# A change to a kernel

A Trainium2 kernel in raw Bass. Each change is traced through the code before it is run; then its result is given, and at the end why.

## The inputs

The reference program's inputs, by name, type and shape:

~~~text
x: float32 [4, 1024, 256]
ctx_1024: float32 [4, 77, 256]
L0_ffn_gate_w: float32 [16, 256]
L0_ffn_gate_b: float32 [16]
L0_ffn_We1: float32 [16, 256, 128]
L0_ffn_be1: float32 [16, 128]
L0_ffn_We2: float32 [16, 128, 256]
L0_ffn_be2: float32 [16, 256]
L0_ffn_We3: float32 [16, 256, 128]
L0_ffn_be3: float32 [16, 128]
L0_ffn_ws1: float32 [256, 256]
L0_ffn_bs1: float32 [256]
L0_ffn_ws2: float32 [256, 256]
L0_ffn_bs2: float32 [256]
L0_ffn_ws3: float32 [256, 256]
L0_ffn_bs3: float32 [256]
~~~

## The kernel

This version passes the check below. Parts that the changes do not touch are left out, as marked.

~~~python
import concourse.bass as bass
from concourse import mybir
ALU = mybir.AluOpType
ACT = mybir.ActivationFunctionType
AX = mybir.AxisListType
F32 = mybir.dt.float32
BF16 = mybir.dt.bfloat16
I32 = mybir.dt.int32
P = 128
QUAD = 32
B, S, D = 4, 1024, 256
CTX = 77
KC = D // P
CH = S // QUAD
W = CH + 1
CUT = 16
PARTS = ((0, CUT), (CUT, 40), (40, CTX))
NT = CTX + QUAD - 1
MASK_CUTS = (72, 36, 12, 0)
MASK_HALF = 36
TILES = B * S // P
TOK = B * S
E = 16
G = 4
I = 128
MS = 2
SLOT_TILES = (2 * TOK + E * (P - 1)) // P
SPARE_TILES = 16
RG = TOK + P
ROW = D + 2
WD = D + 2
XW = D + E + 1
XM = D + E
DUMP = 2 * TOK
BIG = 1e30
TINY = 1.2e-38
EPS = 1e-5
ROUND = 1.5 * 2.0 ** 23
GT = 8
LAG = 2
EARLY = 5
CONSTS = 10
def build(nc, x, ctx, gate_w, gate_b, we1, be1, we2, be2, we3, be3, ws1, bs1, ws2, bs2, ws3, bs3, out):
    def sb(name, shape, dt=F32):
        return nc.alloc_sbuf_tensor(name, shape, dt)
    def ps(name, shape, dt=F32):
        return nc.alloc_psum_tensor(name, shape, dt)
    def sem(name):
        return nc.alloc_semaphore(name)
    cost_skew = nc.dram_tensor("cost_skew", (P, NT * W), F32, kind="Internal").ap()
    mask_skew = nc.dram_tensor("mask_skew", (P, NT * CH), BF16, kind="Internal").ap()
    slot_rows = nc.dram_tensor("slot_rows", (E * RG + SPARE_TILES * P, ROW), F32, kind="Internal").ap()
    results = nc.dram_tensor("results", (DUMP, D), F32, kind="Internal").ap()
    top = [(nc.sbuf_base + 63) // 64 * 64]
    def size(shape, dt):
        n = 2 if dt is BF16 else 4
        for k in shape[1:]:
            n *= k
        return (n + 31) // 32 * 32
    def place(name, shape, dt=F32, at=None):
        cursor = top if at is None else at
        off = cursor[0]
        cursor[0] = off + size(shape, dt)
        assert cursor[0] <= nc.sbuf_usable_end, (name, cursor[0])
        return nc.alloc_sbuf_tensor_at(name, shape, dt, offset=off)
# ... lines 66 to 75 left out
    xk = place("xk", [P, TILES, XW])
# ... lines 77 to 88 left out
    before = place("before", [P, P], BF16)
    onesb = place("onesb", [P, P], BF16)
# ... lines 91 to 108 left out
    R = place("R", [P, NT + 1, W])
    m_at = top[0]
    M = place("M", [P, NT, W])
# ... lines 112 to 114 left out
    F = place("F", [P, NT, W])
    v_at = top[0]
    V = place("V", [P, NT + 1, W], BF16)
# ... lines 118 to 120 left out
    A = place("A", [P, NT + 1, W], BF16)
# ... lines 122 to 127 left out
    ctx_parts = place("ctx_parts", [CTX, 3, B, XW], BF16)
# ... lines 129 to 188 left out
    back += [place(f"back{g}", [P, 4, 2, D], at=cursor) for g in range(4, 8)]
    psT = [[ps(f"psT{h}{c}", [P, 4, P]) for c in range(KC)] for h in range(2)]
    psD = [ps(f"psD{h}", [P, 4, P]) for h in range(2)]
    psC = [ps(f"psC{i}", [P, 512]) for i in range(2)]
    psA = [psC[c][:, 0:B * CTX] for c in range(KC)]
    psM = psD[1][:, :, :].rearrange("p a b -> p (a b)")[:, 0:B * CTX]
    psS = psC[0][:, 384:384 + CTX]
    psG = psC[0][:, 464:464 + E]
    psW = psD[0][:, 0, 0:KC * E].rearrange("p (c e) -> p c e", c=KC)
    psQ = psC[1][0:CTX, 0:B * E].rearrange("i (b e) -> i b e", b=B)
    psL = psD[0][:, :, :].rearrange("p a b -> p (a b)").rearrange("p (t e) -> p t e", e=E)
    psR = psD[1][:, :, :].rearrange("p a b -> p (a b)").rearrange("p (t e) -> p t e", e=E)
    psN = psC[0][:, 0:E]
    psB = psC[1][:, 0:D]
    psX = [psD[h][:, 0:2, :].rearrange("p a b -> p (a b)") for h in range(2)]
    psH = [psT[0][h][:, 0:2, :].rearrange("p a b -> p (a b)") for h in range(2)]
    psY = [psT[1][h][:, 0:2, :].rearrange("p a b -> p (a b)") for h in range(2)]
    psZ = [[psT[1][j][:, :, :].rearrange("p a b -> p (a b)") for j in range(2)], [psC[j][:, :] for j in range(2)]]
    def z_bank(g, j):
        return psZ[0 if g < 2 else 1][j]
    w13f = w13[:, :, :, :].rearrange("p c e i -> p (c e i)")
    w2f = w2[:, :, :].rearrange("p e d -> p (e d)")
    b2f = b2[:, :, :].rearrange("p e d -> p (e d)")
    def live(i, c):
        return not isinstance(i, int) or 0 <= 8 * i + c < SLOT_TILES
    def head(i, c):
        return isinstance(i, int) and 8 * i + c < 0
    def load_expert(eng, regs, i, c):
        eng.reg_load(regs[c % 4], etab[0:1, bass.ds(8 * i + c, 1)])
    def expert(eng, regs, c):
        return eng.snap(regs[c % 4], min_val=0, max_val=(E - 1) * WD)
    LOOPS = (SLOT_TILES - 16) // 8
    def pipeline(eng, step):
        for c in range(-1, 15):
            step(0, c)
        with eng.Fori(1, LOOPS + 1) as i:
            for c in range(7, 15):
                step(i, c)
        for c in range(8 * LOOPS + 15, SLOT_TILES + 3):
            step(0, c)
# ... lines 229 to 261 left out
    mask_turned = sem("mask_turned")
    maskT_ready = sem("maskT_ready")
    maskT_act = sem("maskT_act")
    parts_ready = sem("parts_ready")
    x_nat = sem("x_nat")
    gathered = sem("gathered")
    x2_ready = sem("x2_ready")
# ... lines 269 to 280 left out
    x2T_ready = sem("x2T_ready")
# ... lines 282 to 308 left out
    x_gate_ready = sem("x_gate_ready")
# ... lines 310 to 341 left out
    with nc.Block() as block:
        @block.sync
        def _(sp):
# ... lines 345 to 387 left out
            for g in range(4):
                sp.dma_start(xk[:, 8 * g:8 * g + 8, 0:D], xn_dram[:, 8 * g:8 * g + 8, :]).then_inc(x_nat, 16)
            def read_rows(lo, hi):
                for b in range(B):
                    src = bass.AP(tensor=mask_skew.tensor, offset=(b * QUAD * NT + lo) * CH,
                                  ap=[[(NT + 1) * CH, QUAD], [1, (hi - lo) * CH]])
                    sp.dma_start(maskU[QUAD * b:QUAD * b + QUAD, lo:hi, :].rearrange("p i w -> p (i w)"),
                                 src).then_inc(mask_in, 16)
# ... lines 396 to 411 left out
            def load_slots(i, u):
                sp.reg_load(sp_row[u % 4], rowtab[0:1, bass.ds(8 * i + u, 1)])
                at = sp.snap(sp_row[u % 4], min_val=0, max_val=E * RG + (SPARE_TILES - 1) * P)
                sp.dma_start(xs[:, u, :], slot_rows[bass.ds(at, P), :]).then_inc(xs_loaded[u], 16)
            def load_later(i, u):
                sp.wait_ge(x_turned, 8 * i + u - 7)
                sp.wait_ge(id_copied, 8 * i + u - 7)
                load_slots(i, u)
# ... lines 420 to 436 left out
            def load_results(g):
                sp.dma_start(back[g][:, :, :, :], results_in[:, 4 * g:4 * g + 4, :, :]).then_inc(tail_in[g], 16)
# ... lines 439 to 444 left out
            for g in range(8):
                sp.wait_ge(combined, g + 1)
                sp.dma_start(out_nat[:, 4 * g:4 * g + 4, :], xk[:, 4 * g:4 * g + 4, 0:D]).then_inc(out_done, 16)
            for u in range(8):
                sp.wait_ge(res_out[u], 16 * len(range(u, SLOT_TILES, 8)))
            sp.wait_ge(out_done, 16 * 8)
        @block.gpsimd
        def _(pool):
# ... lines 453 to 461 left out
            pool.memset(bs2_rows[:, :], 0.0).then_inc(bs2_zeroed, 1)
            pool.memset(onesb[:, :], 1.0).then_inc(pool_step, 1)
            pool.memset(before[:, :], 1.0).then_inc(pool_step, 1)
            pool.memset(low_e[:, :, :], TINY).then_inc(pool_step, 1)
# ... lines 466 to 470 left out
            pool.iota(rev_e[:, :], [[-1, E]], base=E, channel_multiplier=0,
                      allow_small_or_imprecise_dtypes=True).then_inc(const_ready, 1)
            pool.iota(lanes[:, :], [[-1, 8]], base=7, channel_multiplier=0,
                      allow_small_or_imprecise_dtypes=True).then_inc(const_ready, 1)
            pool.iota(first_row[:, :], [[RG, E]], base=0, channel_multiplier=0,
                      allow_small_or_imprecise_dtypes=True).then_inc(const_ready, 1)
            for n, (lo, each) in enumerate(((0, TOK // (P // 2)), (P // 2, P // (P // 2)))):
                pool.wait_ge(const_ready, 7 + n)
                pool.iota(base_e[lo:lo + P // 2, :], [[each, E]], base=0, channel_multiplier=0,
                          allow_small_or_imprecise_dtypes=True).then_inc(const_ready, 1)
            pool.wait_ge(const_ready, 9)
            pool.iota(ids[:, :], [[2, TILES]], base=0, channel_multiplier=2 * TILES,
                      allow_small_or_imprecise_dtypes=True).then_inc(const_ready, 1)
            pool.memset(fill[:, 0:D], 0.0).then_inc(fill_ready, 1)
            pool.iota(fill[:, D:ROW], [[1, 2]], base=DUMP, channel_multiplier=1,
                      allow_small_or_imprecise_dtypes=True).then_inc(fill_ready, 1)
            pool.wait_ge(ctx_loaded, 16)
            pool.tensor_copy(ctx_rest[:, :, :], ctx_sb[:, :, :])
            pool.tensor_copy(ctx_parts[:, 0, :, 0:D], ctx_sb[:, :, :]).then_inc(split_step, 1)
            pool.wait_ge(split_step, 1)
            pool.tensor_tensor(ctx_rest[:, :, :], ctx_rest[:, :, :], ctx_parts[:, 0, :, 0:D],
                               ALU.subtract).then_inc(split_step, 1)
            pool.wait_ge(split_step, 2)
            pool.tensor_copy(ctx_parts[:, 1, :, 0:D], ctx_rest[:, :, :]).then_inc(split_step, 1)
            pool.wait_ge(split_step, 3)
            pool.tensor_tensor(ctx_rest[:, :, :], ctx_rest[:, :, :], ctx_parts[:, 1, :, 0:D],
                               ALU.subtract).then_inc(split_step, 1)
            pool.wait_ge(split_step, 4)
            pool.tensor_copy(ctx_parts[:, 2, :, 0:D], ctx_rest[:, :, :]).then_inc(split_step, 1)
            pool.wait_ge(split_step, 5)
            pool.wait_ge(ctx_gate_read, 1)
            left, whole = ctx_rest[:, :, 0:E + 1], ctx_sb[:, :, 0:E + 1]
            pool.tensor_copy(left, whole)
            pool.tensor_copy(ctx_parts[:, 0, :, D:XW], whole).then_inc(split_step, 1)
            for part in range(2):
                pool.wait_ge(split_step, 6 + 2 * part)
                pool.tensor_tensor(left, left, ctx_parts[:, part, :, D:XW], ALU.subtract).then_inc(split_step, 1)
                pool.wait_ge(split_step, 7 + 2 * part)
                ins = pool.tensor_copy(ctx_parts[:, part + 1, :, D:XW], left)
                if part == 0:
                    ins.then_inc(split_step, 1)
            ins.then_inc(parts_ready, 2)
            pool.wait_ge(mask_turned, 4)
            pool.iota(tile_no[:, :], [[1, SLOT_TILES]], base=0, channel_multiplier=0,
                      allow_small_or_imprecise_dtypes=True).then_inc(tables_ready, 1)
            pool.wait_ge(tables_ready, 1)
            pool.iota(tile_row[:, :], [[P, SLOT_TILES]], base=0, channel_multiplier=1,
                      allow_small_or_imprecise_dtypes=True).then_inc(tables_ready, 1)
            for T in range(TILES):
                pool.wait_ge(routed, T // GT + 1)
# ... lines 521 to 525 left out
            def send(i, u):
                pool.wait_ge(y_read, 8 * i + u + 1)
                pool.sem_inc(passed, 1)
                pool.indirect_dma_start(
                    out=results, out_offset=bass.IndirectOffsetOnAxis(ap=idx[:, u:u + 1], axis=0),
                    in_=ys[:, u % 4, :], in_offset=None, bounds_check=DUMP - 1,
                    oob_is_err=False).then_inc(res_out[u], 16)
# ... lines 533 to 538 left out
        def _(act):
# ... lines 540 to 548 left out
            def copy_turned(n):
                act.wait_ge(turned, n + 1)
                if n >= 2:
                    act.wait_ge(dist_ready, n - 1)
                for c in range(KC):
                    ins = act.activation(xT[:, n % 2, c, :, :], psT[n % 2][c][:, :, :], ACT.Copy)
                ins.then_inc(xT_act, 1)
            def inverse_std(h):
                s = slice(CH // 2 * h, CH // 2 * (h + 1))
                act.wait_ge(var_ready, h + 1)
                act.activation(sm[:, 3, s], sm[:, 2, s], ACT.Ln).then_inc(log_ready, 1)
                act.wait_ge(log_ready, h + 1)
                act.activation(sm[:, 1, s], sm[:, 3, s], ACT.Exp, scale=-0.5).then_inc(std_ready, 1)
            def scaled(n):
                act.wait_ge(dist_ready, n + 1)
                act.wait_ge(norm_ready, n // 4 + 1)
                for k in range(4 * n, 4 * n + 4):
                    ins = act.activation(cost[:, :, 1 + k], psD[n % 2][:, k % 4, 0:CTX], ACT.Identity,
                                         scale=sm[:, 1, k:k + 1], bias=sm[:, 9, k:k + 1])
                ins.then_inc(dist_act, 1)
# ... lines 569 to 605 left out
            act.wait_ge(x_gated, 8)
            act.activation(xk[:, :, D:XM], psL, ACT.Copy).then_inc(x_gate_ready, 1)
            for T in range(TILES):
                if T >= 2:
                    act.wait_ge(x_mean_step, T - 1)
                act.activation(psC[0][:, T % 2 * D:T % 2 * D + D], xk[:, T, 0:D], ACT.Copy, scale=-1.0 / D,
                               accum_out=xk[:, T, XM:XW]).then_inc(x_mean_step, 1)
            act.wait_ge(bs2_loaded, 16)
            act.wait_ge(bs2_zeroed, 1)
# ... lines 615 to 621 left out
            act.activation(bs2_rows[2 * QUAD:2 * QUAD + 1, :], psB[2 * QUAD:2 * QUAD + 1, :],
                           ACT.Copy).then_inc(bs2_split, 1)
            act.wait_ge(mask_turned, 4)
            for b in range(B):
                for q in (1, 3):
                    src = psT[q // 2][q % 2][0:CTX, :, :].rearrange("p a b -> p (a b)").bitcast(BF16)
                    src = src.rearrange("i (k p) -> i p k", k=8)
                    ins = act.activation(maskT[:, QUAD * b:QUAD * b + QUAD, 8 * q:8 * q + 8],
                                         src[:, QUAD * b:QUAD * b + QUAD, :], ACT.Copy)
                ins.then_inc(maskT_act, 1)
            act.wait_ge(const_ready, CONSTS)
            act.activation(stage[:, :, D:D + 1], ids[:, :].unsqueeze(2), ACT.Copy).then_inc(ids_staged, 1)
            def turned2(n):
                act.wait_ge(x2_turned, n + 1)
                lo = n % 2 * 2 * P
                act.activation(x2T[:, n // 2, :, lo:lo + 2 * P],
                               psD[0][:, :, :].rearrange("p (c u) t -> p c (u t)", c=KC),
                               ACT.Copy).then_inc(x2T_ready, 1)
            def stage_tile(T):
                act.activation(stage[:, T, 0:D], xk[:, T, 0:D], ACT.Identity, scale=sm[:, 1, T:T + 1],
                               bias=sm[:, 4, T:T + 1]).then_inc(staged, 1)
            def exponentials(g):
                act.wait_ge(shifted, g + 1)
                act.activation(orig[:, GT * g:GT * g + GT, :], t1[:, :, :], ACT.Exp).then_inc(expd, 1)
            def shared_silu_half(g, m):
                act.wait_ge(h_ready, 2 * g + m + 1)
                if g >= 2:
                    act.wait_ge(z_ready, 2 * (g - 1))
                act.activation(silu[:, g % 2, m, :], psT[m][0][:, :, :].rearrange("p a b -> p (a b)"), ACT.Silu,
                               bias=sb1[:, m:m + 1]).then_inc(silu_ready, 1)
            def squares(*Ts):
                for T in Ts:
                    if T >= TILES:
                        continue
                    act.wait_ge(x2_ready, T + 1)
                    if T >= 2:
                        act.wait_ge(squared2, T - 1)
                    act.activation(square[:, T % 2, :], xk[:, T, 0:D], ACT.Square, bias=xk[:, T, XM:XW],
                                   accum_out=sm[:, 2, T:T + 1]).then_inc(squared2, 1)
# ... lines 661 to 715 left out
        def _(pe):
# ... lines 717 to 727 left out
            def centre():
                pe.wait_ge(ctxT_ready, KC)
                for c in range(KC):
                    mm = pe.matmul(psM, mean_w[:, :], ctxT[:, c, :, :].rearrange("p b i -> p (b i)"),
                                   start=(c == 0), stop=(c == KC - 1))
                mm.then_inc(mean_spread, 1)
                pe.wait_ge(squares_ready, KC)
                for b in range(B):
                    for c in range(KC):
                        mm = pe.matmul(psS[QUAD * b:QUAD * b + QUAD, :], ones[:, :], ctx_sq[:, c, b, :],
                                       start=(c == 0), stop=(c == KC - 1))
                mm.then_inc(aa_spread, 1)
            def warm_up(n):
                for _ in range(n):
                    pe.matmul(psT[1][1][:, :, :].rearrange("p a b -> p (a b)"), onesb[:, :],
                              onesb[:, :].unsqueeze(1).to_broadcast([P, 4, P]), start=True, stop=True)
            def turn(n):
                h = n % 2
                pe.wait_ge(x_loaded[n // 2], 16)
                if n >= 2:
                    pe.wait_ge(xT_act, n - 1)
                for c in range(KC):
                    for k in range(4):
                        mm = pe.transpose(psT[h][c][:, k, :], xc[:, 4 * n + k, c * P:(c + 1) * P], ident[:, :])
                mm.then_inc(turned, 1)
            def distances(n):
# ... lines 754 to 783 left out
            def turn_nat(n):
                if n >= 2:
                    pe.wait_ge(nat_copied, n - 1)
                for c in range(KC):
                    for k in range(4):
                        mm = pe.transpose(psT[n % 2][c][:, k, :], xk[:, 4 * n + k, c * P:(c + 1) * P], ident[:, :])
                mm.then_inc(nat_turned, 1)
            def gate(n):
                pe.wait_ge(nat_copied, n + 1)
                for k in range(4):
                    for c in range(KC):
                        mm = pe.matmul(psL[:, 4 * n + k, :], xT[:, n % 2, c, k, :], gwT[:, c, :],
                                       start=(c == 0), stop=(c == KC - 1))
                mm.then_inc(x_gated, 1)
# ... lines 798 to 809 left out
            pe.wait_ge(bs2_step, 1)
            pe.matmul(psB, ident[:, :], bs2b[:, :], start=True, stop=False)
            pe.matmul(psB, minus[:, :], bs2_part[:, 0, :], start=False, stop=True).then_inc(bs2_left, 1)
            pe.wait_ge(bs2_step, 2)
            pe.matmul(psB, ident[:, :], bs2b[:, :], start=True, stop=False)
            pe.matmul(psB, minus[:, :], bs2_part[:, 0, :], start=False, stop=False)
            pe.matmul(psB, minus[:, :], bs2_part[:, 1, :], start=False, stop=True).then_inc(bs2_left, 1)
            pe.wait_ge(const_ready, CONSTS)
            pe.wait_ge(nat_copied, 8)
            pe.wait_ge(mask_ready, len(MASK_CUTS))
            warm_up(16)
            pe.wait_ge(mask_in, 2 * 16 * B)
            for q in range(4):
                dst = psT[q // 2][q % 2][0:CTX, :, :].rearrange("p a b -> p (a b)").bitcast(BF16)
                for k in range(8):
                    mm = pe.transpose(dst[:, k * P:(k + 1) * P], maskU[:, :, 8 * q + k], identb[:, :])
                mm.then_inc(mask_turned, 1)
            def gather(T):
                if T % GT == 0:
                    pe.wait_ge(maskT_ready, T // GT + 1)
                    pe.wait_ge(maskT_act, T // GT + 1)
                if T >= 2:
                    pe.wait_ge(x2_ready, T - 1)
                b, j = T // 8, T % 8
                lhs = maskT[:, 32 * b + 4 * j:32 * b + 4 * j + 4, :].rearrange("i p k -> i (p k)")
                for part in range(3):
                    mm = pe.matmul(psC[T % 2][:, 0:XW], lhs, ctx_parts[:, part, b, :], start=(part == 0), stop=(part == 2))
                mm.then_inc(gathered, 1)
            def turn2(n):
                pe.wait_ge(staged, 2 * n + 2)
                if n:
                    pe.wait_ge(x2T_ready, n)
                else:
                    pe.wait_ge(x_gate_ready, 1)
                for u in range(2):
                    for c in range(KC):
                        mm = pe.transpose(psD[0][:, 2 * c + u, :], stage[:, 2 * n + u, c * P:(c + 1) * P], ident[:, :])
                mm.then_inc(x2_turned, 1)
            def ranks(g):
                pe.wait_ge(oh_ready, g + 1)
                out_ = psR[:, GT * g:GT * g + GT, :]
                pe.matmul(out_, before[:, :], ohb[:, GT * g:GT * g + GT, :], start=True, stop=False)
                pe.matmul(out_, onesb[:, :], base_e[:, :].unsqueeze(1).to_broadcast([P, GT, E]), start=False, stop=False)
                if g:
                    pe.matmul(out_, onesb[:, :], prevb[:, g, :].unsqueeze(1).to_broadcast([P, GT, E]),
                              start=False, stop=False)
                for t in range(GT - 1):
                    later = GT - 1 - t
                    mm = pe.matmul(psR[:, GT * g + t + 1:GT * g + GT, :], onesb[:, :],
                                   ohb[:, GT * g + t, :].unsqueeze(1).to_broadcast([P, later, E]),
                                   start=False, stop=(t == GT - 2))
                mm.then_inc(ranked, 1)
            def shared_h_part(g, m, w):
                if w == 0:
                    if g == 0:
                        pe.wait_ge(maskT_ready, B)
                        pe.wait_ge(maskT_act, B)
                    elif m == 0 or g > 2:
                        pe.wait_ge(act_ready, 2 * g - 1 + m)
                    else:
                        pe.wait_ge(z_used, 2 * g)
                    pe.wait_ge(x2T_ready, 2 * g + 2)
                for c in range(KC):
                    mm = pe.matmul(psT[m][w][:, :, :].rearrange("p a b -> p (a b)"),
# ... lines 874 to 877 left out
            def shared_h(g, m):
                for w in range(2):
                    shared_h_part(g, m, w)
            def shared_z_tile(g, j, u):
                if j == u == 0:
                    pe.wait_ge(act_ready, 2 * g + 2)
                if u == 0:
                    if g == 2:
                        pe.wait_ge(x2_ready, TILES)
                        pe.wait_ge(fill_rows_ready, 2)
                    elif g > 2:
                        pe.wait_ge(z_used, 2 * (g - 1) + j + 1)
                z = z_bank(g, j)[:, u * D:(u + 1) * D]
                pe.matmul(z, onesb[0:3 * QUAD, :], bs2_rows[0:3 * QUAD, :], start=True, stop=False)
                for m in range(MS):
                    mm = pe.matmul(z, silu[:, g % 2, m, (2 * j + u) * P:(2 * j + u + 1) * P], sw2[:, m, :],
# ... lines 894 to 896 left out
            def shared_z(g):
                for j in range(2):
                    for u in range(2):
                        shared_z_tile(g, j, u)
            pe.wait_ge(parts_ready, 3)
            pe.wait_ge(shared_small, 96)
            pe.wait_ge(bs2_split, 1)
            pe.wait_ge(x_mean_step, TILES)
            for T in range(GT + 5):
                gather(T)
            warm_up(6)
            for n in range(3):
                turn2(n)
                warm_up((4, 4, 0)[n])
            ranks(0)
            turn2(3)
            for T in range(GT + 5, 2 * GT + 2):
                gather(T)
            warm_up(8)
            for g in range(1, TILES // GT):
                n = GT * (g + 1)
                more = n < TILES
                if g >= 2:
                    shared_z(g - 2)
                if more:
                    gather(n + 2)
                    gather(n + 3)
                if g == 1:
                    warm_up(4)
                for pair in range(GT // 2):
                    turn2(GT // 2 * g + pair)
                    shared_h_part(g - 1, pair // 2, pair % 2)
                    if pair == 1 and more:
                        gather(n + 4)
                ranks(g)
                for T in range(n + 5, min(n + GT + 2, TILES)):
                    gather(T)
            pe.wait_ge(totals_ready, 1)
            pe.wait_ge(x2_ready, TILES)
            pe.matmul(psN, onesb[:, :], prevb[:, TILES // GT, :], start=True, stop=True).then_inc(counted, 1)
            pe.wait_ge(x2T_ready, TILES // 2)
            for g in range(TILES // GT - 1, EARLY):
                shared_h(g, 0)
                shared_z(g - 1)
                shared_h(g, 1)
            shared_z(EARLY - 1)
            pe_expert = [pe.alloc_register(f"pe_expert{u}") for u in range(4)]
            def pe_step_of(i, c):
                q = 8 * i + c
                if live(i, c + 1):
                    r = c + 1
# ... lines 948 to 966 left out
                if live(i, c - 2):
# ... lines 968 to 971 left out
                    pe.matmul(psY[c % 2], hgT[:, (c - 2) % 4, :], w2f[:, bass.ds(e, D)],
                              start=True, stop=True).then_inc(y_done, 1)
            pe.wait_ge(etab_ready, 1)
            pe.wait_ge(expert_weights_loaded, 112)
# ... lines 976 to 985 left out
        def _(dve):
            done = [0]
            def link(ins):
                done[0] += 1
                ins.then_inc(dve_step, 1)
                dve.wait_ge(dve_step, done[0])
            def start(ins):
                done[0] += 1
                ins.then_inc(dve_step, 1)
            def settle():
                dve.wait_ge(dve_step, done[0])
            def variance(s, ready):
                me, m2e, mo, m2o = (stats[:, s, i] for i in (1, 2, 4, 5))
                dve.tensor_tensor(sm[:, 6, s], m2e, m2o, ALU.add)
                link(dve.tensor_tensor(sm[:, 5, s], me, mo, ALU.subtract))
                link(dve.tensor_tensor(sm[:, 5, s], sm[:, 5, s], sm[:, 5, s], ALU.mult))
                link(dve.scalar_tensor_tensor(out=sm[:, 6, s], in0=sm[:, 5, s], scalar=D / 4.0, in1=sm[:, 6, s],
                                              op0=ALU.mult, op1=ALU.add))
                dve.tensor_scalar(sm[:, 2, s], sm[:, 6, s], 1.0 / D, EPS, ALU.mult, ALU.add).then_inc(ready, 1)
            def half(h):
                return slice(CH // 2 * h, CH // 2 * (h + 1))
            def statistics(g):
                dve.wait_ge(x_loaded[g], 16)
                for k in range(8 * g, 8 * g + 8):
                    ins = dve.bn_stats(stats[:, k, :], xc[:, k, :])
                start(ins)
            def inverse_root(s, row=2):
                v, r, t = sm[:, row, s], sm[:, 1, s], sm[:, 8, s]
                link(dve.tensor_tensor(t, r, r, ALU.mult))
                link(dve.tensor_tensor(t, t, v, ALU.mult))
                link(dve.tensor_scalar(t, t, -0.5, 1.5, ALU.mult, ALU.add))
                link(dve.tensor_tensor(r, r, t, ALU.mult))
            def norms(h):
                s = half(h)
                r, t = sm[:, 1, s], sm[:, 8, s]
                dve.wait_ge(std_ready, h + 1)
                inverse_root(s)
                link(dve.tensor_tensor(t, r, r, ALU.mult))
                dve.tensor_tensor(sm[:, 9, s], sm[:, 6, s], t, ALU.mult).then_inc(norm_ready, 1)
            def squared(n):
                dve.wait_ge(dist_ready, n + 1)
                dve.wait_ge(norm_ready, n // 4 + 1)
                for k in range(4 * n, 4 * n + 4):
                    ins = dve.tensor_scalar(cost[:, :, 1 + k], psD[n % 2][:, k % 4, 0:CTX], sm[:, 1, k:k + 1],
                                            sm[:, 9, k:k + 1], ALU.mult, ALU.add)
                ins.then_inc(dist_dve, 1)
# ... lines 1032 to 1061 left out
            def clip(part):
                lo, hi = PARTS[part]
                c = cost[:, lo:hi, 1:W]
                ins = dve.tensor_tensor(c, c, aa_row[:, lo:hi].unsqueeze(2).to_broadcast([P, hi - lo, CH]), ALU.add)
                if part == 0:
                    link(ins)
                    ins = dve.tensor_scalar(c, c, 0.0, None, ALU.max)
                ins.then_inc(clipped, 1)
            def refine(part):
                lo, hi = PARTS[part]
                c, r, d, i = (m[:, lo:hi, 1:W] for m in (cost, root, rest, inv))
                if part == 0:
                    dve.wait_ge(clipped, 1)
                dve.wait_ge(inverted, part + 1)
                link(dve.tensor_tensor(r, c, i, ALU.mult))
                link(dve.scalar_tensor_tensor(out=d, in0=r, scalar=-0.5, in1=i, op0=ALU.mult, op1=ALU.mult))
                dve.scalar_tensor_tensor(out=c, in0=d, scalar=1.5, in1=r, op0=ALU.add,
                                         op1=ALU.mult).then_inc(cost_ready[part], 1)
# ... lines 1080 to 1092 left out
            def left_wins(t):
                dve.tensor_tensor(M[:, t, 1:W], R[:, t + 1, 0:CH], M[:, t, 1:W], ALU.is_lt)
# ... lines 1095 to 1114 left out
            def flags(t):
                return dve.scalar_tensor_tensor(out=cst[:, t, 0:CH], in0=F[:, t, 1:W], scalar=0.5, in1=M[:, t, 1:W],
                                                op0=ALU.mult, op1=ALU.max)
            left = list(range(1, QUAD)) + [0]
            link(flags(NT - 1))
            def rev(tns, t):
                return bass.AP(tensor=tns, offset=t * W + CH, ap=[[tns.shape[1] * W, P], [-1, W]])
            def path(t):
                return dve.scalar_tensor_tensor(out=mask[:, t, :], in0=V[:, t, 1:W], scalar=1.0,
                                                in1=A[:, t + 1, 0:CH], op0=ALU.is_ge, op1=ALU.subtract)
# ... lines 1125 to 1130 left out
                if t:
                    dve.stream_shuffle(A[:, t, CH:W], V[:, t, 0:1], left)
                    start(dve.scalar_tensor_tensor(out=A[:, t, 0:CH], in0=cst[:, t, 0:CH], scalar=0.5,
                                                   in1=V[:, t, 0:CH], op0=ALU.mult, op1=ALU.is_lt))
                ins = path(t)
                if t:
                    settle()
                if t in MASK_CUTS:
                    ins.then_inc(mask_ready, 1)
            dve.wait_ge(mask_turned, 4)
            for b in range(B):
                for q in (0, 2):
                    src = psT[q // 2][q % 2][0:CTX, :, :].rearrange("p a b -> p (a b)").bitcast(BF16)
                    src = src.rearrange("i (k p) -> i p k", k=8)
                    ins = dve.tensor_copy(maskT[:, QUAD * b:QUAD * b + QUAD, 8 * q:8 * q + 8],
                                          src[:, QUAD * b:QUAD * b + QUAD, :])
                ins.then_inc(maskT_ready, 1)
            def take(*Ts):
                for T in Ts:
                    if T >= TILES:
                        continue
                    dve.wait_ge(gathered, T + 1)
                    dve.tensor_tensor(xk[:, T, :], psC[T % 2][:, 0:XW], xk[:, T, :], ALU.add).then_inc(x2_ready, 1)
            def shared_act_half(g, m):
                dve.wait_ge(silu_ready, 2 * g + m + 1)
                dve.scalar_tensor_tensor(out=silu[:, g % 2, m, :],
                                         in0=psT[m][1][:, :, :].rearrange("p a b -> p (a b)"),
                                         scalar=sb3[:, m:m + 1], in1=silu[:, g % 2, m, :],
                                         op0=ALU.add, op1=ALU.mult).then_inc(act_ready, 1)
            def shared_act(g):
                for m in range(MS):
                    shared_act_half(g, m)
            def shared_add(g):
                for j in range(2):
                    n = 2 * g + j
                    dve.wait_ge(z_ready, n + 1)
                    pair = xk[:, 2 * n:2 * n + 2, 0:D]
                    dve.tensor_tensor(pair, z_bank(g, j).rearrange("p (t d) -> p t d", t=2), pair,
                                      ALU.add).then_inc(z_used, 1)
            def over_e(ap):
                return ap.unsqueeze(2).to_broadcast([P, GT, E])
            def line(a):
                return a[:, :, :].rearrange("p t e -> p (t e)")
            def select(g):
                s = slice(GT * g, GT * g + GT)
                po = orig[:, s, :]
                HE = GT * E
                dve.wait_ge(expd, g + 1)
                link(dve.tensor_reduce(r2[:, :], po, AX.X, ALU.add))
                link(dve.reciprocal(r2[:, :], r2[:, :]))
                link(dve.tensor_tensor(po, po, over_e(r2[:, :]), ALU.mult))
                link(dve.tensor_tensor(score[:, :, :], po, gb[:, :].unsqueeze(1).to_broadcast([P, GT, E]), ALU.add))
                pr = score[:, :, :].rearrange("p t (h two) -> p (t h) two", two=2)
                hi, lo = (line(a)[:, 0:HE // 2] for a in (t1, t2))
                dve.tensor_tensor(hi, pr[:, :, 0], pr[:, :, 1], ALU.max)
                link(dve.tensor_tensor(lo, pr[:, :, 0], pr[:, :, 1], ALU.min))
                hi2, lo2 = (a.rearrange("p (g two) -> p g two", two=2) for a in (hi, lo))
                gsf, gkf, gpf = (line(a) for a in (gs, gk, gp))
                dve.tensor_tensor(gsf, hi2[:, :, 0], hi2[:, :, 1], ALU.max)
                dve.tensor_tensor(gkf, hi2[:, :, 0], hi2[:, :, 1], ALU.min)
                link(dve.tensor_tensor(gpf, lo2[:, :, 0], lo2[:, :, 1], ALU.max))
                link(dve.tensor_tensor(gkf, gkf, gpf, ALU.max))
                link(dve.tensor_tensor(gsf, gsf, gkf, ALU.add))
                sq = [P, GT, G, G]
                other = gs[:, :, :].unsqueeze(2).to_broadcast(sq)
                own = gs[:, :, :].unsqueeze(3).to_broadcast(sq)
                v4 = t1[:, :, :].rearrange("p t (g h) -> p t g h", g=G)
                low4 = low_e[:, :, :].unsqueeze(1).to_broadcast(sq)
                link(dve.tensor_tensor(v4, own, other, ALU.subtract))
                link(dve.tensor_tensor(v4, v4, low4, ALU.is_lt))
                link(dve.tensor_reduce(gk[:, :, :], v4, AX.X, ALU.add))
                link(dve.tensor_scalar(gpf, gkf, 1.5, -BIG, ALU.is_ge, ALU.mult))
                sc4, t34 = (a[:, :, :].rearrange("p t (g h) -> p (t g) h", g=G) for a in (score, t3))
                g4 = [P, GT * G, E // G]
                link(dve.tensor_tensor(t34, sc4, gpf.unsqueeze(2).to_broadcast(g4), ALU.add))
                rev = rev_e[:, :].unsqueeze(1).to_broadcast([P, GT, E])
                for w in range(2):
                    link(dve.tensor_reduce(r1[:, :], t3[:, :, :], AX.X, ALU.max))
                    link(dve.tensor_tensor(t1[:, :, :], t3[:, :, :], over_e(r1[:, :]), ALU.is_equal))
                    link(dve.tensor_tensor(t1[:, :, :], t1[:, :, :], rev, ALU.mult))
                    link(dve.tensor_reduce(r1[:, :], t1[:, :, :], AX.X, ALU.max))
                    link(dve.tensor_tensor(oh[:, w, s, :], t1[:, :, :], over_e(r1[:, :]), ALU.is_equal))
                    if w == 0:
                        link(dve.scalar_tensor_tensor(out=t3[:, :, :], in0=oh[:, w, s, :], scalar=-4.0 * BIG,
                                                      in1=t3[:, :, :], op0=ALU.mult, op1=ALU.add))
                dve.tensor_tensor(ohb[:, s, :], oh[:, 0, s, :], oh[:, 1, s, :], ALU.add).then_inc(oh_ready, 1)
            def count(g):
                dve.wait_ge(oh_ready, g + 1)
                link(dve.tensor_reduce(t2[:, 0, :], ohb[:, GT * g:GT * g + GT, :].rearrange("p t e -> p e t"), AX.X,
                                       ALU.add))
                if g == 0:
                    dve.tensor_copy(prevb[:, 1, :], t2[:, 0, :])
                else:
                    ins = dve.tensor_tensor(prevb[:, g + 1, :], t2[:, 0, :], prevb[:, g, :], ALU.add)
                    if g == TILES // GT - 1:
                        ins.then_inc(totals_ready, 1)
            def weigh(g):
                s = slice(GT * g, GT * g + GT)
                link(dve.tensor_tensor(prod_w[:, :, :, :], orig[:, s, :].unsqueeze(1).to_broadcast([P, 2, GT, E]),
                                       oh[:, :, s, :], ALU.mult))
                return dve.tensor_reduce(wt[:, :, s], prod_w[:, :, :, :], AX.X, ALU.add)
            def place_rows(g):
                s = slice(GT * g, GT * g + GT)
                two = [P, 2, GT, E]
                dve.wait_ge(ranked, g + 1)
                link(dve.tensor_tensor(prod_s[:, :, :, :], psR[:, s, :].unsqueeze(1).to_broadcast(two), oh[:, :, s, :],
                                       ALU.mult))
                link(dve.tensor_reduce(slotf[:, :, :], prod_s[:, :, :, :], AX.X, ALU.add))
                if g == 0:
                    dve.wait_ge(ids_staged, 1)
                dve.tensor_copy(stage[:, s, D + 1:ROW], slotf[:, 0, :].unsqueeze(2))
                dve.tensor_copy(slot[:, :, s], slotf[:, :, :]).then_inc(routed, 1)
            dve.wait_ge(shared_small, 96)
            dve.wait_ge(const_ready, CONSTS)
            dve.wait_ge(x_nat, 64)
            dve.wait_ge(x_gate_ready, 1)
            dve.wait_ge(x_mean_step, TILES)
            take(*range(GT))
            for g in range(TILES // GT):
                s = slice(GT * g, GT * g + GT)
                n = GT * (g + 1)
                take(n)
                dve.wait_ge(squared2, n)
                dve.tensor_scalar(sm[:, 6, s], sm[:, 2, s], 1.0 / D, EPS, ALU.mult, ALU.add)
                take(n + 1)
                dve.wait_ge(std2_ready, g + 1)
                inverse_root(s, 6)
                start(dve.tensor_tensor(t1[:, :, :], xk[:, s, D:XM], over_e(sm[:, 1, s]), ALU.mult))
                dve.tensor_tensor(sm[:, 4, s], xk[:, s, XM], sm[:, 1, s], ALU.mult).then_inc(norm2_ready, 1)
                settle()
                link(dve.tensor_reduce(r1[:, :], t1[:, :, :], AX.X, ALU.max))
                dve.tensor_tensor(t1[:, :, :], t1[:, :, :], over_e(r1[:, :]), ALU.subtract).then_inc(shifted, 1)
                take(n + 2)
                if g >= 2:
                    shared_add(g - 2)
                select(g)
                count(g)
                if g:
                    weigh(g - 1)
                take(n + 3, n + 4)
                place_rows(g)
                take(n + 5, n + 6)
                if 0 < g < TILES // GT - 1:
                    shared_act_half(g - 1, 0)
                    take(n + 7)
                    shared_act_half(g - 1, 1)
                else:
                    take(n + 7)
            dve.wait_ge(counted, 1)
            dve.tensor_tensor(fill_row[:, :], psN, first_row[:, :], ALU.add).then_inc(fill_rows_ready, 1)
            start(dve.tensor_scalar(te[:, :], psN, (P - 1) / 2.0, 1.0 / P, ALU.add, ALU.mult))
            settle()
            dve.memset(one_e[:, :], 1.0).then_inc(fill_rows_ready, 1)
            link(dve.tensor_scalar(te[:, :], te[:, :], ROUND, None, ALU.add))
            link(dve.tensor_scalar(te[:, :], te[:, :], -ROUND, None, ALU.add))
            dve.tensor_scalar(jump[:, :], te[:, :], -float(P), float(RG), ALU.mult, ALU.add)
            link(dve.tensor_tensor_scan(tend[:, :], one_e[:, :], te[:, :], 0.0, ALU.mult, ALU.add))
            shared_act_half(TILES // GT - 2, 0)
            link(weigh(TILES // GT - 1))
            sq = [P, SLOT_TILES, E]
            dve.wait_ge(tables_ready, 2)
            link(dve.tensor_tensor(passed_e[:, :, :], tend[:, :].unsqueeze(1).to_broadcast(sq),
                                   tile_no[:, :].unsqueeze(2).to_broadcast(sq), ALU.is_le))
            shared_act_half(TILES // GT - 2, 1)
            start(dve.tensor_tensor(jumps[:, :, :], passed_e[:, :, :], jump[:, :].unsqueeze(1).to_broadcast(sq), ALU.mult))
            shared_act_half(TILES // GT - 1, 0)
            link(dve.tensor_reduce(tmp[:, 0:SLOT_TILES], passed_e[:, :, :], AX.X, ALU.add))
            shared_add(TILES // GT - 2)
            dve.tensor_scalar(etab[:, :], tmp[:, 0:SLOT_TILES], float(E - 1), float(WD), ALU.min, ALU.mult)
            shared_act_half(TILES // GT - 1, 1)
            link(dve.tensor_reduce(rowf[:, :], jumps[:, :, :], AX.X, ALU.add))
            link(dve.tensor_tensor(rowf[:, :], rowf[:, :], tile_row[:, :], ALU.add))
            dve.tensor_copy(rowtab[:, :], rowf[:, :]).then_inc(etab_ready, 1)
# ... lines 1304 to 1306 left out
            for g in range(TILES // GT, EARLY):
                shared_act_half(g, 0)
                shared_add(g - 1)
                shared_act_half(g, 1)
            shared_add(EARLY - 1)
            dve_expert = [dve.alloc_register(f"dve_expert{u}") for u in range(4)]
# ... lines 1313 to 1345 left out
            def combine(g):
                dve.wait_ge(tail_in[g], 16)
                dve.wait_ge(z_used, 2 * g + 2)
                for w in range(2):
                    for T in range(4 * g, 4 * g + 4):
                        ins = dve.scalar_tensor_tensor(out=xk[:, T, 0:D], in0=back[g][:, T % 4, w, :],
                                                       scalar=wt[:, w, T:T + 1], in1=xk[:, T, 0:D],
                                                       op0=ALU.mult, op1=ALU.add)
                    if w == 0:
                        link(ins)
                ins.then_inc(combined, 1)
# ... lines 1357 to 1373 left out
def kernel(**inputs):
# ... lines 1375 to 1382 left out
    for name in names:
        a = _np.ascontiguousarray(inputs[name])
        arrays[f"in_{name}"] = a
        args.append(nc.dram_tensor(f"in_{name}", a.shape, _mybir.dt.from_np(a.dtype), kind="ExternalInput").ap())
    out = nc.dram_tensor("out_0", (4, 1024, 256), _mybir.dt.float32, kind="ExternalOutput").ap()
# ... lines 1388 to 1391 left out
~~~

## The check

Each version is built for the chip and then run in the instruction-level simulator with its race detector on. The run must end, and the outputs must be finite and agree with the reference within bounds. A version can fail by a data race, a semaphore race, a deadlock, NaN or inf, wrong values, a read of memory that it has not written, or a refusal by the build. The simulator fills memory that was never written with NaN and refuses most reads of bytes that still belong to an earlier tile. The race detector takes semaphore waits and drains, with what follows from them, as order. Queue order serves between TensorE's matmuls and transposes, except in the row-tile case below; on another engine it does not order a compute instruction's write after an earlier compute instruction's read, whatever the distance. It also counts as data races, when nothing orders them, two engines on one PSUM bank and 32-partition quadrant, reads included; two matmuls from different row tiles of one tiling mode into one bank and quadrant; and two Pool instructions in which different Q7 cores both read or both write the same 16 partitions, the cores being counted from each operand's start partition. A wait on an engine's compute instruction covers its earlier compute instructions. Most reads of SBUF or PSUM bytes last written under another tensor's name are refused, padding included.

## Change 1, to the kernel above

~~~diff
--- before.py
+++ after.py
@@ -204,6 +204,9 @@
     psH = [psT[0][h][:, 0:2, :].rearrange("p a b -> p (a b)") for h in range(2)]
     psY = [psT[1][h][:, 0:2, :].rearrange("p a b -> p (a b)") for h in range(2)]
     psZ = [[psT[1][j][:, :, :].rearrange("p a b -> p (a b)") for j in range(2)], [psC[j][:, :] for j in range(2)]]
+    spare = psD[0][:, :, :].rearrange("p a b -> p (a b)")
+    def gather_bank(T):
+        return ((psC[0], psC[1], spare)[T % 3] if T < GT else psC[T % 2])[:, 0:XW]
     def z_bank(g, j):
         return psZ[0 if g < 2 else 1][j]
     w13f = w13[:, :, :, :].rearrange("p c e i -> p (c e i)")
@@ -737,9 +740,9 @@
                         mm = pe.matmul(psS[QUAD * b:QUAD * b + QUAD, :], ones[:, :], ctx_sq[:, c, b, :],
                                        start=(c == 0), stop=(c == KC - 1))
                 mm.then_inc(aa_spread, 1)
-            def warm_up(n):
+            def warm_up(n, bank=psT[1][1]):
                 for _ in range(n):
-                    pe.matmul(psT[1][1][:, :, :].rearrange("p a b -> p (a b)"), onesb[:, :],
+                    pe.matmul(bank[:, :, :].rearrange("p a b -> p (a b)"), onesb[:, :],
                               onesb[:, :].unsqueeze(1).to_broadcast([P, 4, P]), start=True, stop=True)
             def turn(n):
                 h = n % 2
@@ -824,23 +827,26 @@
                 for k in range(8):
                     mm = pe.transpose(dst[:, k * P:(k + 1) * P], maskU[:, :, 8 * q + k], identb[:, :])
                 mm.then_inc(mask_turned, 1)
+            warm_up(6, psD[1])
             def gather(T):
                 if T % GT == 0:
                     pe.wait_ge(maskT_ready, T // GT + 1)
                     pe.wait_ge(maskT_act, T // GT + 1)
-                if T >= 2:
+                if T == 2:
+                    pe.wait_ge(x_gate_ready, 1)
+                if T >= GT:
                     pe.wait_ge(x2_ready, T - 1)
+                elif T >= 3:
+                    pe.wait_ge(x2_ready, T - 2)
                 b, j = T // 8, T % 8
                 lhs = maskT[:, 32 * b + 4 * j:32 * b + 4 * j + 4, :].rearrange("i p k -> i (p k)")
                 for part in range(3):
-                    mm = pe.matmul(psC[T % 2][:, 0:XW], lhs, ctx_parts[:, part, b, :], start=(part == 0), stop=(part == 2))
+                    mm = pe.matmul(gather_bank(T), lhs, ctx_parts[:, part, b, :], start=(part == 0), stop=(part == 2))
                 mm.then_inc(gathered, 1)
             def turn2(n):
                 pe.wait_ge(staged, 2 * n + 2)
                 if n:
                     pe.wait_ge(x2T_ready, n)
-                else:
-                    pe.wait_ge(x_gate_ready, 1)
                 for u in range(2):
                     for c in range(KC):
                         mm = pe.transpose(psD[0][:, 2 * c + u, :], stage[:, 2 * n + u, c * P:(c + 1) * P], ident[:, :])
@@ -904,14 +910,18 @@
             pe.wait_ge(x_mean_step, TILES)
             for T in range(GT + 5):
                 gather(T)
-            warm_up(6)
+                if 2 <= T < GT:
+                    warm_up(1, psD[1])
+            warm_up(6, psD[1])
             for n in range(3):
                 turn2(n)
-                warm_up((4, 4, 0)[n])
+                warm_up((4, 4, 0)[n], psD[1])
             ranks(0)
             turn2(3)
             for T in range(GT + 5, 2 * GT + 2):
                 gather(T)
+            pe.wait_ge(maskT_ready, B)
+            pe.wait_ge(maskT_act, B)
             warm_up(8)
             for g in range(1, TILES // GT):
                 n = GT * (g + 1)
@@ -931,10 +941,14 @@
                 ranks(g)
                 for T in range(n + 5, min(n + GT + 2, TILES)):
                     gather(T)
+                    if g == 2:
+                        pe.wait_ge(x2T_ready, n // 2)
+                        warm_up(3, psD[0])
             pe.wait_ge(totals_ready, 1)
             pe.wait_ge(x2_ready, TILES)
             pe.matmul(psN, onesb[:, :], prevb[:, TILES // GT, :], start=True, stop=True).then_inc(counted, 1)
             pe.wait_ge(x2T_ready, TILES // 2)
+            warm_up(4, psD[0])
             for g in range(TILES // GT - 1, EARLY):
                 shared_h(g, 0)
                 shared_z(g - 1)
@@ -1137,20 +1151,21 @@
                     settle()
                 if t in MASK_CUTS:
                     ins.then_inc(mask_ready, 1)
-            dve.wait_ge(mask_turned, 4)
-            for b in range(B):
+            def turned_mask(b):
                 for q in (0, 2):
                     src = psT[q // 2][q % 2][0:CTX, :, :].rearrange("p a b -> p (a b)").bitcast(BF16)
                     src = src.rearrange("i (k p) -> i p k", k=8)
                     ins = dve.tensor_copy(maskT[:, QUAD * b:QUAD * b + QUAD, 8 * q:8 * q + 8],
                                           src[:, QUAD * b:QUAD * b + QUAD, :])
                 ins.then_inc(maskT_ready, 1)
+            dve.wait_ge(mask_turned, 4)
+            turned_mask(0)
             def take(*Ts):
                 for T in Ts:
                     if T >= TILES:
                         continue
                     dve.wait_ge(gathered, T + 1)
-                    dve.tensor_tensor(xk[:, T, :], psC[T % 2][:, 0:XW], xk[:, T, :], ALU.add).then_inc(x2_ready, 1)
+                    dve.tensor_tensor(xk[:, T, :], gather_bank(T), xk[:, T, :], ALU.add).then_inc(x2_ready, 1)
             def shared_act_half(g, m):
                 dve.wait_ge(silu_ready, 2 * g + m + 1)
                 dve.scalar_tensor_tensor(out=silu[:, g % 2, m, :],
@@ -1246,6 +1261,7 @@
             dve.wait_ge(x_gate_ready, 1)
             dve.wait_ge(x_mean_step, TILES)
             take(*range(GT))
+            turned_mask(1)
             for g in range(TILES // GT):
                 s = slice(GT * g, GT * g + GT)
                 n = GT * (g + 1)
@@ -1261,21 +1277,26 @@
                 link(dve.tensor_reduce(r1[:, :], t1[:, :, :], AX.X, ALU.max))
                 dve.tensor_tensor(t1[:, :, :], t1[:, :, :], over_e(r1[:, :]), ALU.subtract).then_inc(shifted, 1)
                 take(n + 2)
+                select(g)
+                count(g)
                 if g >= 2:
                     shared_add(g - 2)
-                select(g)
-                count(g)
+                take(n + 3, n + 4)
+                if g == TILES // GT - 1:
+                    shared_act_half(g - 1, 0)
+                place_rows(g)
+                if g == 0:
+                    turned_mask(2)
                 if g:
-                    weigh(g - 1)
-                take(n + 3, n + 4)
-                place_rows(g)
+                    shared_act_half(g - 1, 1 if n == TILES else 0)
                 take(n + 5, n + 6)
                 if 0 < g < TILES // GT - 1:
-                    shared_act_half(g - 1, 0)
-                    take(n + 7)
                     shared_act_half(g - 1, 1)
+                take(n + 7)
+                if g == 0:
+                    turned_mask(3)
                 else:
-                    take(n + 7)
+                    weigh(g - 1)
             dve.wait_ge(counted, 1)
             dve.tensor_tensor(fill_row[:, :], psN, first_row[:, :], ALU.add).then_inc(fill_rows_ready, 1)
             start(dve.tensor_scalar(te[:, :], psN, (P - 1) / 2.0, 1.0 / P, ALU.add, ALU.mult))
@@ -1285,13 +1306,11 @@
             link(dve.tensor_scalar(te[:, :], te[:, :], -ROUND, None, ALU.add))
             dve.tensor_scalar(jump[:, :], te[:, :], -float(P), float(RG), ALU.mult, ALU.add)
             link(dve.tensor_tensor_scan(tend[:, :], one_e[:, :], te[:, :], 0.0, ALU.mult, ALU.add))
-            shared_act_half(TILES // GT - 2, 0)
             link(weigh(TILES // GT - 1))
             sq = [P, SLOT_TILES, E]
             dve.wait_ge(tables_ready, 2)
             link(dve.tensor_tensor(passed_e[:, :, :], tend[:, :].unsqueeze(1).to_broadcast(sq),
                                    tile_no[:, :].unsqueeze(2).to_broadcast(sq), ALU.is_le))
-            shared_act_half(TILES // GT - 2, 1)
             start(dve.tensor_tensor(jumps[:, :, :], passed_e[:, :, :], jump[:, :].unsqueeze(1).to_broadcast(sq), ALU.mult))
             shared_act_half(TILES // GT - 1, 0)
             link(dve.tensor_reduce(tmp[:, 0:SLOT_TILES], passed_e[:, :, :], AX.X, ALU.add))
~~~

### Trace

1. The hunks, in order.
- `gather_bank(T)`: for T < 8 it cycles psC[0], psC[1], psD[0]; from T = 8 it gives psC[T % 2].
- `warm_up` gains a `bank` argument, default psT[1][1].
- A new `warm_up(6, psD[1])` follows the mask transposes. `gather` gets new waits, and `turn2(0)` loses its wait on `x_gate_ready`.
- The warm-ups from the gathers up to `ranks(0)` go to psD[1]. New waits on `maskT_ready` and `maskT_act` at 4 precede `warm_up(8)`.
- At g == 2 each late gather is followed by a wait `x2T_ready >= 12` and warm-ups into psD[0]. `warm_up(4, psD[0])` follows `x2T_ready >= 16`.
- DVE: the mask copy is split into `turned_mask(0..3)`, spread over the start and group 0. `take` reads `gather_bank(T)`.
- DVE group loop: `shared_add`, `shared_act_half` and `weigh` move, and two halves leave the tail.

2. Does the three-bank rotation overwrite an unread result? Gather 2 goes to psD[0], gather 3 to psC[0] with `x2_ready >= 1` (take 0 done), gather 4 to psC[1] with 2, gather 5 to psD[0] with 3 (take 2 done), gather 6 to psC[0] with 4, gather 7 to psC[1] with 5. The general `T - 2` is exactly the count after take T-3. At the seam, gather 8 uses psC[0], last filled by gather 6, and waits for 7, which is take 6. Gather 9 uses psC[1], last filled by gather 7, and waits for 8. Gather 10 waits for 9, take 8. The rotation holds. XW is 256 + 16 + 1 = 273 fp32 columns, inside a 512-column bank.

3. Who still reads psD[0] before gather 2? psL lies there, and ACT copies it with `x_gate_ready`; gather 2 waits for that. PE had also waited `x_mean_step >= TILES`, whose increments are later on ACT. After the gathers, turn2(0) writes psD[0]: the last reader of gather data there is take 5, and gather 8's wait for 7 covers it. The removed wait in turn2 is thus replaced by the one in gather 2, earlier in the same queue.

4. Can the first warm-ups into psD[1] meet a reader? Earlier readers are `squared` on odd n and the psM readers. PE has waited `mask_ready >= 4` before this point, and DVE's path work comes after the cost matrix those reads produced. Part of that chain (the lines between clip and the path) is left out, but the mask cannot be computed before both engines' costs exist. The next user is `ranks(0)` in psR, written by PE itself with start=True. The last psD[1] warm-up is issued before `ranks(0)` (the counts are 4, 4, 0), so no rank is destroyed before `place_rows(0)` reads it. Operands are full 128-row `onesb`, 512 output columns: one row tile, one bank.

5. The mask now stays in psT much longer. Does anything overwrite it? Between the transposes and the new `pe.wait_ge(maskT_ready, B)` PE writes only psC, psD[0] and psD[1]. The `warm_up(8)` into psT[1][1] follows both waits at 4. DVE reads psT[0][0] and psT[1][0], ACT reads psT[0][1] and psT[1][1]: separate banks. No psT bank conflict.

6. Do the mask waits close a cycle? Gather 8 needs `maskT_ready >= 2`; turned_mask(1) follows take 7, which needs only gather 7. Gather 16 needs 3: turned_mask(2) follows place_rows(0), which needs ranks(0), issued before gather 13. Gather 12 needs `x2_ready >= 11`, that is take 10, before select(0). Gather 17 needs 16, take 15. Then PE waits for 4, and turned_mask(3) follows take 15, whose gather was issued. Each gather reads only rows 32b..32b+31 of maskT, which later copies do not write. No cycle here.

7. Does moving `shared_add(g-2)` after select and count starve PE? At g = 2 PE runs shared_z(0), needing `act_ready >= 2`; DVE gave both halves of group 0 in g = 1. Pair 2 needs `z_used >= 2` from shared_add(0), which now follows select(2). select(2) needs `expd` 3 from ACT, whose input `shifted` DVE has already given. Gather 28 at pair 1 needs `x2_ready >= 27`, take 26, before select. take 28 then needs pair 1 only. `ranks(2)` comes after pair 3, and place_rows(2) comes after shared_add(0). At g = 3 the same with shared_z(1), `act_ready >= 4`, `z_used >= 4`. No cycle among PE and DVE.

8. The activation halves. For g = 1: half(0,0), takes 21 and 22, half(0,1), take 23. For g = 2: halves of group 1 likewise around takes 29 to 31. For g = 3: half(2,0) before place_rows(3), half(2,1) after. So `act_ready` reaches 2, 4, 6 in the original order, and the two tail calls removed were exactly halves (2,0) and (2,1). Half(2,0) needs `silu_ready` 5, from h parts at pairs 0 and 1, with `z_ready >= 2` already met.
Could ACT issue `squares(21)` or `squares(23)` ahead of the matching silu? Then half(0,0) or half(0,1), now ahead of those takes, would block. ACT's loop is left out. The h parts and turn2 come before gather 21 on PE, so ACT can serve them before those squares, but its order is not printed; this stays open, without evidence of a fault.

9. The new `x2T_ready >= 12` after gather 29: n = 24, so n // 2 = 12, and turn2(8..11) were already issued. ACT's twelfth copy has its input. It covers every read of psD[0], so the three warm-ups there have no concurrent reader. turn2(12) waits for the same 12 and overwrites with transposes. It would block only if ACT put squares(30) or (31) before turned2(11), again in left-out lines. At the end, 16 covers all copies before `warm_up(4, psD[0])`; the later psX user on psD[0] is PE itself.

10. `weigh(g-1)` moved to the end. It reads `orig` and `oh` slices of its own group, which later groups do not write. Its unlinked reduce of prod_w is followed by links in the next group; after g = 3, `start(te)` and `settle()` come before weigh(3) writes prod_w, and a wait covers earlier instructions. The Trainium skill's VectorE page warns that the pipeline drain does not make a same-engine read-after-write safe; weigh's product is linked before its reduce, and weigh(3) itself is linked. `count` reading t2 is followed by links before the next select writes it.

11. `shared_add` is later, so its writes to xk tiles 0..7 fall further behind the staging reads and still precede combine, which waits on `z_used`. `jumps`, `tend` and `rowf` keep their links after the removals; the removed halves carried none. The semaphores in the hunks keep one incrementing engine each.

12. Weighing: no printed line leaves a race, a lost value or a cycle. The riskiest new access is the gather into psD[0], closed by `pe.wait_ge(x_gate_ready, 1)` before it and by gather 8's `x2_ready >= 7` before turn2(0). The remaining risk is a deadlock with ACT's unprinted order. The forecast is a pass.

Verdict before the run: it passes the check (chance of passing: 77 in 100).

### Result

The version passed the check. It also gave the right result on a Trainium2 chip.

## Why change 1 passed

A near version failed with a data race:

~~~text
PsumBankConflict: PSUM bank conflict (core 0): DVE READ(psD1) and the earlier PE WRITE(psD1) both use PSUM bank 5, partitions 0-31, and nothing orders them: the earlier instruction is PE instruction #561 and engine DVE is only synchronized with PE instructions through #549.
Prior Instruction I-3083 :  PE Matmult out=[dt.float32@psD1_set+384:[[512, 128], [1, 128]]] in=[dt.bfloat16@onesb_71_set:[[128, 128], [1, 128]], dt.bfloat16@onesb_71_set:[[128, 128], [1, 128]]] start_tensor_calc=True stop_tensor_calc=True tile_size=(128, 128) tile_position=(0, 0) 
[cut]
~~~

From that version to this one:

~~~diff
--- before.py
+++ after.py
@@ -205,7 +205,7 @@
     psY = [psT[1][h][:, 0:2, :].rearrange("p a b -> p (a b)") for h in range(2)]
     psZ = [[psT[1][j][:, :, :].rearrange("p a b -> p (a b)") for j in range(2)], [psC[j][:, :] for j in range(2)]]
-    spare = [psD[h][:, :, :].rearrange("p a b -> p (a b)") for h in range(2)]
+    spare = psD[0][:, :, :].rearrange("p a b -> p (a b)")
     def gather_bank(T):
-        return ((psC[0], psC[1], spare[0], spare[1])[T % 4] if T < GT else psC[T % 2])[:, 0:XW]
+        return ((psC[0], psC[1], spare)[T % 3] if T < GT else psC[T % 2])[:, 0:XW]
     def z_bank(g, j):
         return psZ[0 if g < 2 else 1][j]
@@ -745,7 +745,4 @@
                     pe.matmul(bank[:, :, :].rearrange("p a b -> p (a b)"), onesb[:, :],
                               onesb[:, :].unsqueeze(1).to_broadcast([P, 4, P]), start=True, stop=True)
-            def warm_beside(n):
-                for _ in range(n):
-                    pe.matmul(spare[1][:, 512 - P:512], onesb[:, :], onesb[:, :], start=True, stop=True)
             def turn(n):
                 h = n % 2
@@ -840,6 +837,6 @@
                 if T >= GT:
                     pe.wait_ge(x2_ready, T - 1)
-                elif T >= 4:
-                    pe.wait_ge(x2_ready, T - 3)
+                elif T >= 3:
+                    pe.wait_ge(x2_ready, T - 2)
                 b, j = T // 8, T % 8
                 lhs = maskT[:, 32 * b + 4 * j:32 * b + 4 * j + 4, :].rearrange("i p k -> i (p k)")
@@ -914,6 +911,6 @@
             for T in range(GT + 5):
                 gather(T)
-                if 3 <= T < GT:
-                    warm_beside(2)
+                if 2 <= T < GT:
+                    warm_up(1, psD[1])
             warm_up(6, psD[1])
             for n in range(3):
~~~

The place most likely to break is where PE keeps warming while DVE drains gathers. `gather_bank` returns only psC[0], psC[1] and psD[0] for T < 8, and psC afterwards. The new `warm_up(1, psD[1])` therefore writes a bank that no `take` reads. Apart from further warm-ups, its next content is `ranks(0)`, issued later on PE with `start=True`.

The near version put `spare[1]`, which is psD[1], into a rotation of four, so gathers 3 and 7 landed there. `warm_beside(2)` then wrote columns 384 to 511 of the same bank after each gather from 3 to 7. DVE reads 273 columns, 0 to 272, so no byte overlapped. The message still reports bank 5: PE #561 writes `psD1_set+384`, while DVE is synchronized only through #549. The DVE reader is likely take 3. Its `gathered` wait covers gather 3 but not the later warm-ups.

The deciding rule is that two engines must be ordered per bank and quadrant, not per byte. The message applies it, and the Trainium skill's PSUM page says disjoint columns of one bank still collide on the chip. psD[0], the third bank, is guarded by `pe.wait_ge(x_gate_ready, 1)` and by the `x2_ready` waits. The near version on a chip: not run.

The trace in hindsight. The forecast was right. Steps 2 and 4 decided it together: gathers use psC[0], psC[1] and psD[0], and psD[1] has no reader until `ranks(0)`. Step 12 names the gather into psD[0] as riskiest; the near run shows the closer danger was a warm-up sharing a gather's bank, which step 4 closed without dwelling on it. Steps 8 and 9 left ACT's order open, and step 4 rested partly on a left-out chain. The passing run settles for the simulator that these neither deadlock nor race; the chip run gave the right result.

To carry over. When filler matmuls are added beside PSUM results that another engine is draining, compare their banks and quadrants rather than their columns, and check that the reader's wait covers the fillers, that the fillers come after a wait for the reader, or that no reader uses that bank.
